# A change to a kernel

A Trainium2 kernel in raw Bass. Each change is traced through the code before it is run; then its result is given, and at the end why.

## The inputs

The reference program's inputs, by name, type and shape:

~~~text
x: float32 [16, 128, 128]
ctx_1024: float32 [16, 128, 128]
fside_BxS2_0: float32 [16, 128]
itok_BxS2_0_7: int32 [16, 128]
mask_BxS2_bf0: bool [16, 128]
L0_attn_w_qkv: float32 [128, 384]
L0_attn_w_out: float32 [128, 128]
L0_xattn_Wq: float32 [128, 128]
L0_xattn_Wk_b: float32 [8, 128, 128]
L0_xattn_Wv_b: float32 [8, 128, 128]
L0_xattn_Wo: float32 [128, 128]
L0_xattn_bo: float32 [128]
L0_ffn_in_proj_w: float32 [384, 128]
L0_ffn_in_proj_b: float32 [384]
L0_ffn_out_proj_w: float32 [128, 128]
L0_ffn_out_proj_b: float32 [128]
L0_ffn_ln1_g: float32 [128]
L0_ffn_ln1_b: float32 [128]
L0_ffn_ln2_g: float32 [128]
L0_ffn_ln2_b: float32 [128]
L0_ffn_wg: float32 [128, 8]
L0_ffn_w1: float32 [8, 128, 512]
L0_ffn_b1: float32 [8, 512]
L0_ffn_w2: float32 [8, 512, 128]
L0_ffn_b2: float32 [8, 128]
~~~

## The kernel

This version passes the check below. Parts that the changes do not touch are left out, as marked.

~~~python
import numpy as np
import concourse.bass as bass
from concourse import mybir
from contextlib import ExitStack
B, S, D = 16, 128, 128
H, HD = 16, 8
NBUCKET = 8
MH, MHD = 4, 32
E, FF = 8, 512
CAP = B * S // E
EPS = 1e-5
MASKED = float(2 ** 100)
QUADS = 4
T = 2 * B
PERIODS = range(-4, T + 6)
Y0_STATS, Y0_ROWS, Y0_TURN = 20, 21, 22
def live(t):
    return 0 <= t < T
SORT_TILES = 23
SORT_GROUP = 4
SORT_GROUPS = 6
SORT_FROM = 6
def sort_group(p):
    return p - SORT_FROM if 0 <= p - SORT_FROM < SORT_GROUPS else None
def tiles_of(i):
    return range(SORT_GROUP * i, min(SORT_GROUP * (i + 1), SORT_TILES))
def decoder_kernel(nc, x, ctx, fside, fsideT, itokT, pad, padT, w_qkv, w_out, wq, wkv, wo, bo,
# ... lines 28 to 31 left out
    ALU, ACT, AX = mybir.AluOpType, mybir.ActivationFunctionType, mybir.AxisListType
    FC = FF // 128
    nloads = [0]
    NPOS = S // B
    st = ExitStack()
    with st:
        def sb(name, shape, dt=f32):
            return st.enter_context(nc.sbuf_tensor(name, shape, dt))
        def sem(name):
            return st.enter_context(nc.semaphore(name))
        w_qkv_sb = sb("w_qkv_sb", [128, 3 * D])
        w_out_sb = sb("w_out_sb", [128, 2, D])
# ... lines 44 to 56 left out
        ident = sb("ident", [128, 128])
# ... lines 58 to 60 left out
        before = sb("before", [128, 128], bf16)
# ... lines 62 to 89 left out
        xn = sb("xn", [128, D])
        xnT = sb("xnT", [128, S])
# ... lines 92 to 103 left out
        ofT = sb("ofT", [128, S])
# ... lines 105 to 122 left out
        earlier = room[:, 6132:6196].rearrange("p (e f) -> p e f", e=NBUCKET)
# ... lines 124 to 145 left out
        def over_wkv(n, *dims):
            used[0] += n
            part = spare[:, used[0] - n:used[0]]
            return part.rearrange("p (a b) -> p a b", b=dims[0]) if dims else part
# ... lines 150 to 159 left out
        pick_bf = sb("pick_bf", [128, B, E], bf16)
        def kblk(rows, g, n):
            half = (kv_sb[rows, :, :].rearrange("p b n -> p (b n)"),
                    w1t_sb[rows, :, :, :].rearrange("p a b c -> p (a b c)"))[g // 8]\
                .rearrange("p (g j s) -> p g j s", g=B // 2, j=MH)
            return half[:, g % 8:g % 8 + n]
        ps = st.enter_context(nc.psum_tensor("ps", [128, 8, 512], f32))
        bank = [ps[:, i, :] for i in range(8)]
# ... lines 168 to 190 left out
        def bcast(v):
            return v.unsqueeze(2).broadcast_to([128, B, E])
        def group(g):
            return slice(32 * g, 32 * g + 32)
        def v_slots(t):
            pairs = vaug[:, t % 4, :, :].rearrange("p h c -> p (h c)").rearrange("p (m c) -> p m c", c=64)
            return bass.AP(pairs.tensor, pairs.offset, [list(pairs.ap[0]), [64, H // 2], [48, 2], [1, HD]])
        def keysT(t):
            return qk_sb[:, t % 4, 1, :]
        @block.sync
        def _(sp):
# ... lines 202 to 204 left out
            sp.dma_start(x_sb[:, 4:B, :], x[4:B].rearrange("b s d -> s b d")).then_inc(s["x_rest_in"], 16)
            sp.dma_start(w_out_sb[:, 0, :], w_out).then_inc(s["attn_w_in"], 16)
            sp.dma_start(ctx_sb[:, :, :], ctx.rearrange("b s d -> s b d")).then_inc(s["ctx_in"], 16)
            sp.wait_ge(s["zeros_ready"], 1)
# ... lines 209 to 214 left out
            sp.dma_start(wq_sb[:, :], wq).then_inc(s["xw_in"], 16)
            sp.dma_start(w_out_sb[:, 1, :], wo).then_inc(s["xw_in"], 16)
            sp.dma_start(bo_rows[:, :], bo.partition_broadcast(128)).then_inc(s["xw_in"], 16)
            loads = [(w1t_sb[:, :, :, :], w1t.rearrange("e (c p) d -> p e c d", p=128)),
# ... lines 219 to 230 left out
            def bucket_weights(i):
                for t in tiles_of(i):
                    e = sp.value_load(tile_bucket[0:1, t:t + 1], min_val=0, max_val=NBUCKET - 1)
                    sp.dma_start(wkv_sb[:, t % 8, :], wkv[bass.ds(e, 1), :, :].rearrange("o d n -> d (o n)"))\
                      .then_inc(wkv_in[i % 2], 16)
            def masks_to_rows(i):
                sp.wait_ge(s["xmask_ready"], 4 * i + 4)
                sp.wait_ge(s["xmaskT_ready"], 4 * i + 4)
                for a in range(2):
                    sp.dma_start(mask_rows[a, :, 4 * i:4 * i + 4, :], both_masks[:, a, 4 * i:4 * i + 4, :])\
                      .then_inc(s["masks_out"], 16)
            def masks_by_group(i):
                sp.wait_ge(s["masks_out"], 32 * i + 32)
                if i == 3:
                    for g in range(QUADS):
                        sp.wait_ge(sT_done[g], B + 4)
                for a in range(2):
                    rows = mask_rows[a, :, 4 * i:4 * i + 4, :].rearrange("(c r) b k -> r c (b k)", r=32)
                    for g in range(QUADS):
                        sp.dma_start(masks[i][group(g), a].rearrange("r c b k -> r c (b k)"), rows)\
                          .then_inc(masks_in[i], 16)
# ... lines 252 to 255 left out
            rows = ctx_sorted.rearrange("(t p) d -> p t d", p=128)
            sp.dma_start(srt[:, 0:SORT_GROUP, :], rows[:, 0:SORT_GROUP]).then_inc(s["sorted_in"], 16)
            sp.dma_start(srt[:, SORT_GROUP:SORT_TILES, :], rows[:, SORT_GROUP:]).then_inc(s["sorted_rest_in"], 16)
            for i in range(SORT_GROUPS):
                n = len(tiles_of(i))
                sp.wait_ge(s["kvs_copied"], 2 * i + 2)
                rows = kv_sorted[512 * i:512 * i + 128 * n].rearrange("(t p) n -> p t n", p=128)
                sp.dma_start(rows, kv_stage[:, i % 2, 0:n, :]).then_inc(kvs_stored[i % 2], 16)
                if i + 2 < SORT_GROUPS:
                    bucket_weights(i + 2)
# ... lines 266 to 283 left out
        def _(dve):
# ... lines 285 to 294 left out
            def negative_pick():
                dve.wait_ge(s["consts_in"], 48)
                dve.tensor_copy(negsel[:, :, :], heads[:, 1, :].unsqueeze(2).broadcast_to([128, QUADS, S]))\
                   .then_inc(s["ones_ready"], 1)
            def scale_wq():
                dve.wait_ge(s["wqkv_in"], 16)
                dve.tensor_scalar(w_qkv_sb[:, 0:D], w_qkv_sb[:, 0:D], HD ** -0.5, None, ALU.mult)\
                   .then_inc(s["wq_ready"], 1)
            def norm_stats(t):
                if t == 0:
                    dve.wait_ge(s["x_in"], 16)
                if t == 1:
                    dve.wait_ge(s["x_more_in"], 16)
                if t == 4:
                    dve.wait_ge(s["x_rest_in"], 16)
                if t >= B:
                    dve.wait_ge(s["resid_done"], t - B + 1)
                dve.bn_stats(stats[:, :], x_sb[:, t % B, :]).then_inc(s["bn_step"], 1)
            def norm_aggregate(t):
                dve.wait_ge(s["bn_step"], 2 * t + 1)
                if t >= 1:
                    dve.wait_ge(s["xn_ready"], t)
                dve.bn_aggr(mv[:, :], stats[:, :]).then_inc(s["bn_step"], 1)
            def norm_variance(t):
                dve.wait_ge(s["bn_step"], 2 * t + 2)
                if t >= 1:
                    dve.wait_ge(s["pow_done"], t)
                dve.tensor_scalar(veps[:, :], mv[:, 1:2], EPS, None, ALU.add).then_inc(s["veps_ready"], 1)
            def norm_rows(t):
                dve.wait_ge(s["pow_done"], t + 1)
                if t >= 1:
                    dve.wait_ge(s["xT_done"], t)
                dve.tensor_scalar(xn[:, :], x_sb[:, t % B, :], mv[:, 0:1], rstd[:, :],
                                  ALU.subtract, ALU.mult).then_inc(s["xn_ready"], 1)
            def spread(dst, rows):
                return dve.tensor_tensor(dst, rows.unsqueeze(1).broadcast_to([128, QUADS, S]),
                                         heads[:, 0, :].unsqueeze(2).broadcast_to([128, QUADS, S]), ALU.mult)
            def keys_by_head(t):
                if t == 0:
                    dve.wait_ge(s["consts_in"], 48)
                dve.wait_ge(s["qk_copied"], t + 1)
                if t >= 2:
                    dve.wait_ge(s["s_low"], 2 * t - 2)
                    dve.wait_ge(s["s_high"], 2 * t - 2)
                spread(kTm[:, t % 2, :, :], keysT(t)).then_inc(s["kTm_ready"], 1)
            def queries_by_head(t):
                dve.wait_ge(s["qk_copied"], t + 1)
                if t >= 2:
                    for g in range(QUADS):
                        dve.wait_ge(sT_done[g], t - 1)
                spread(qTm[:, t % 2, :, :], qk_sb[:, t % 4, 0, :]).then_inc(s["qTm_ready"], 1)
            def maxima(t):
                m4 = m_pad[:, :].rearrange("p (g c) -> p g c", c=32)
                if t >= 1:
                    dve.wait_ge(s["mT_done"], t)
                dve.wait_ge(s["s_low"], 2 * t + 2)
                dve.tensor_reduce(m4[:, 0:2, 0:QUADS], ps[:, 0:2, :].rearrange("p g (j k) -> p g j k", j=QUADS),
                                  AX.X, ALU.max).then_inc(s["max_low"], 1)
                dve.wait_ge(s["s_high"], 2 * t + 2)
                dve.tensor_reduce(m4[:, 2:4, 0:QUADS], ps[:, 2:4, :].rearrange("p g (j k) -> p g j k", j=QUADS),
                                  AX.X, ALU.max).then_inc(s["max_high"], 1)
            def divide(t):
                dve.wait_ge(s["oTT_done"], t + 1)
                o16 = bank[3][:, 0:2 * S].rearrange("p (h c) -> p h c", c=16)
                dve.reciprocal(rden[:, :], o16[:, :, HD]).then_inc(s["den_done"], 1)
                dve.wait_ge(s["den_done"], t + 1)
                if t >= 2:
                    dve.wait_ge(s["fT_done"], t - 1)
                dve.tensor_tensor(o_sb[:, t % 2, :].rearrange("p (h d) -> p h d", d=HD), o16[:, :, 0:HD],
                                  rden[:, :].unsqueeze(2).broadcast_to([128, H, HD]),
                                  ALU.mult).then_inc(s["o_ready"], 1)
            def residual(t):
                if t >= B:
                    dve.wait_ge(s["bo_added"], t - B + 1)
                dve.wait_ge(s["proj_done"], t + 1)
                rows = x_sb[:, t % B, :]
                dve.tensor_tensor(rows, rows, bank[2][:, 128:256], ALU.add).then_inc(s["resid_done"], 1)
            def bucket_hots():
                dve.wait_ge(s["sort_in"], 48)
                dve.tensor_copy(itok_f, itokT_i[:, :]).then_inc(s["sort_step"], 1)
                dve.wait_ge(s["sort_step"], 1)
                dve.tensor_tensor(hotT, itok_f.unsqueeze(2).broadcast_to([128, B, NBUCKET]),
                                  bucket_no.unsqueeze(1).broadcast_to([128, B, NBUCKET]), ALU.is_equal)\
                   .then_inc(s["counting"], 1)
                dve.wait_ge(s["counting"], 1)
                dve.tensor_reduce(over[:, :, 0], hotT.rearrange("p b e -> p e b"), AX.X, ALU.add)\
                   .then_inc(s["sort_step"], 1)
                dve.wait_ge(s["sort_step"], 2)
                dve.tensor_copy(bucket_sums, over[:, :, 0]).then_inc(s["counting"], 1)
            def bucket_slots():
                done = [2]
                def settle(ins):
                    done[0] += 1
                    ins.then_inc(s["sort_step"], 1)
                    dve.wait_ge(s["sort_step"], done[0])
                dve.wait_ge(s["counts_copied"], 1)
                settle(dve.tensor_tensor(over, counted[:, 128:136].unsqueeze(2).broadcast_to([128, NBUCKET, 16]),
                                         steps_of_128.unsqueeze(1).broadcast_to([128, NBUCKET, 16]), ALU.is_gt))
                settle(dve.tensor_reduce(ntiles, over, AX.X, ALU.add))
                settle(dve.tensor_tensor(earlier, ntiles.unsqueeze(1).broadcast_to([128, NBUCKET, NBUCKET]),
                                         before_e, ALU.mult))
                settle(dve.tensor_reduce(first, earlier, AX.X, ALU.add))
                settle(dve.tensor_tensor(beyond, first, ntiles, ALU.add))
                settle(dve.tensor_scalar(first, first, 128.0, None, ALU.mult))
                settle(dve.tensor_tensor(spot, counted[:, 0:128].rearrange("p (b e) -> p b e", e=NBUCKET),
                                         first.unsqueeze(1).broadcast_to([128, B, NBUCKET]), ALU.add))
                settle(dve.tensor_tensor(spot, spot, hotT, ALU.mult))
                settle(dve.tensor_reduce(slot_f, spot, AX.X, ALU.add))
                dve.tensor_copy(slot_i[:, :], slot_f).then_inc(s["slots_ready"], 1)
                settle(dve.tensor_tensor(passed, beyond.unsqueeze(1).broadcast_to([128, 24, NBUCKET]),
                                         tile_no.unsqueeze(2).broadcast_to([128, 24, NBUCKET]), ALU.is_le))
                settle(dve.tensor_reduce(bucket_f, passed, AX.X, ALU.add))
                dve.tensor_scalar(tile_bucket[:, :], bucket_f, float(NBUCKET - 1), None, ALU.min)\
                   .then_inc(s["buckets_ready"], 1)
            def pad_masks():
                dve.wait_ge(s["times_in"], 64)
                dve.tensor_scalar(negpad, pad_words[:, :, :].bitcast(mybir.dt.uint8), MASKED, -MASKED,
                                  ALU.mult, ALU.add).then_inc(s["negpad_ready"], 1)
                dve.tensor_scalar(negpadT[:, :], padT_words[:, :].bitcast(mybir.dt.uint8), MASKED, -MASKED,
                                  ALU.mult, ALU.add).then_inc(s["negpad_ready"], 1)
                dve.wait_ge(s["negpad_ready"], 2)
            def cross_masks(b):
                dve.scalar_tensor_tensor(xmask[:, b, :], tk[:, b, :], tq[:, b:b + 1], negpad[:, b, :],
                                         ALU.is_le, ALU.mult).then_inc(s["xmask_ready"], 1)
                dve.tensor_scalar(xmaskT[:, b, :], tk[:, b, :], tq[:, b:b + 1], negpadT[:, b:b + 1],
                                  ALU.is_ge, ALU.mult).then_inc(s["xmaskT_ready"], 1)
            def y0_stats(b):
                dve.wait_ge(s["resid_done"], B + b + 1)
                dve.bn_stats(st16[:, b, :], x_sb[:, b, :]).then_inc(s["st_step"], 1)
            def y0_variance(b):
                dve.wait_ge(s["st_step"], b + 1)
                dve.bn_aggr(mv16[:, b, :], st16[:, b, :]).then_inc(s["mv_step"], 1)
                dve.wait_ge(s["mv_step"], b + 1)
                dve.tensor_scalar(ve16[:, b:b + 1], mv16[:, b:b + 1, 1], EPS, None, ALU.add)\
                    .then_inc(s["ve_ready"], 1)
            def y0_rows(b):
                dve.wait_ge(s["rs_ready"], b + 1)
                dve.tensor_scalar(y0[:, b, :], x_sb[:, b, :], mv16[:, b, 0:1], rs16[:, b:b + 1],
                                  ALU.subtract, ALU.mult).then_inc(s["y0_ready"], 1)
            for p in PERIODS:
                if p == -1:
# ... lines 436 to 439 left out
                    norm_rows(3)
                if live(p + 1):
                    maxima(p + 1)
                if live(p + 2) and p != -1:
                    keys_by_head(p + 2)
                if live(p + 4) and p != -1:
# ... lines 446 to 485 left out
            for i in range(4):
# ... lines 487 to 489 left out
                for j in range(MH - 1):
                    rows = slice(MHD * j, MHD * (j + 1))
                    dve.tensor_scalar(kblk(rows, 4 * i, 4)[:, :, j, :], quad[2 * (i % 2) + 1][rows],
                                      inb_col[rows, 1:2], None, ALU.add).then_inc(s["k_ready"], 1)
            def mha_sum(n):
                dve.wait_ge(s["f_exped"], n + 1)
                dve.tensor_reduce(dsum[:, n, :], p_sb[:, (n // 4) % 2, n % 4, :, :], AX.X, ALU.add)\
                    .then_inc(s["f_sum"], 1)
                dve.wait_ge(s["f_sum"], n + 1)
                dve.reciprocal(drec[:, n, :], dsum[:, n, :]).then_inc(s["f_drec"], 1)
# ... lines 500 to 506 left out
            def z_stats(b, k):
                dve.wait_ge(s["z_ready"], B * k + b + 1)
                dve.bn_stats(st16[:, b, :], z16[:, b, :]).then_inc(s["st_step"], 1)
            def pair_variance(b, k):
                dve.wait_ge(s["st_step"], B * (k + 1) + b + 1)
                for a in (b - 1, b):
                    dve.bn_aggr(mv16[:, a, :], st16[:, a, :]).then_inc(s["mv_step"], 1)
                dve.wait_ge(s["mv_step"], B * (k + 1) + b + 1)
                dve.tensor_scalar(ve16[:, b - 1:b + 1], mv16[:, b - 1:b + 1, 1], EPS, None, ALU.add)\
                    .then_inc(s["ve_ready"], 1)
            def z_scaled(b, k, scale):
                dve.wait_ge(s["mv_step"], B * (k + 1) + b + 1)
                dve.scalar_tensor_tensor(z16[:, b, :], z16[:, b, :], mv16[:, b, 0:1], scale, ALU.subtract, ALU.mult)\
                   .then_inc(s["w_ready"], 1)
            def z_rows(b, k, bias, dst, done):
                dve.wait_ge(s["rs_ready"], B + k * (B // 2) + b // 2 + 1)
                dve.wait_ge(s["w_ready"], B * k + b + 1)
                dve.scalar_tensor_tensor(dst[:, b, :], z16[:, b, :], rs16[:, b:b + 1], bias, ALU.mult, ALU.add)\
                   .then_inc(s[done], 1)
# ... lines 526 to 541 left out
            def route(ins):
                routed[0] += 1
                ins.then_inc(s["route_step"], 1)
                dve.wait_ge(s["route_step"], routed[0])
# ... lines 546 to 562 left out
            for m in range(B + 5):
# ... lines 564 to 572 left out
                if 0 <= b < B:
                    dve.wait_ge(s["ffn_done"], b + 1)
                    dve.scalar_tensor_tensor(z16[:, b, :], bank[4 + b % 4][:, 0:D], gate[:, b:b + 1], y1[:, b, :],
                                             ALU.mult, ALU.add).then_inc(s["z_ready"], 1)
                if m >= 5:
                    z_rows(m - 5, 1, x_sb[:, m - 5, :], y0, "out_rows")
# ... lines 579 to 585 left out
        def _(pool):
            pool.wait_ge(s["ones_ready"], 2)
            def norm_power(t):
                pool.wait_ge(s["veps_ready"], t + 1)
                if t >= 1:
                    pool.wait_ge(s["xn_ready"], t)
                pool.tensor_tensor(rstd[:, :], veps[:, :], minus_half[:, :], ALU.pow)\
                    .then_inc(s["pow_done"], 1)
            def scatter_ctx(b):
                if b == 0:
                    pool.wait_ge(s["ctx_in"], 16)
                    pool.wait_ge(s["zero_rows"], 16)
                    pool.wait_ge(s["slots_ready"], 1)
                pool.indirect_dma_start(ctx_sorted[:, :], bass.IndirectOffsetOnAxis(slot_i[:, b:b + 1], 0),
                                        ctx_sb[:, b, :], None).then_inc(s["scattered"], 16)
            def gather_kv(b):
                if b == 0:
                    for done in kvs_stored:
                        pool.wait_ge(done, 8 * SORT_GROUPS)
                pool.indirect_dma_start(kv_sb[:, b, :], None, kv_sorted[:, :],
                                        bass.IndirectOffsetOnAxis(slot_i[:, b:b + 1], 0)).then_inc(kv_in[b // 2], 16)
            def v_place(t):
                pool.wait_ge(kv_in[(t - B) // 2], 32)
                pool.wait_ge(s["pv_done"], t - 2)
                pool.tensor_copy(v_slots(t), kv_sb[:, t - B, D:2 * D].rearrange("p (m w d) -> p m w d", w=2, d=HD))\
                    .then_inc(s["v_placed"], 1)
            def add_bo(t):
                if t == B:
                    pool.wait_ge(s["xw_in"], 48)
                pool.wait_ge(s["xn_ready"], t + 1)
                rows = x_sb[:, t % B, :]
                pool.tensor_tensor(rows, rows, bo_rows[:, :], ALU.add).then_inc(s["bo_added"], 1)
            def y0_power(b):
                pool.wait_ge(s["ve_ready"], b + 1)
                pool.tensor_tensor(rs16[:, b:b + 1], ve16[:, b:b + 1], half16[:, b:b + 1], ALU.pow)\
                    .then_inc(s["rs_ready"], 1)
            for p in PERIODS:
                if live(p + 4):
                    norm_power(p + 4)
                if 0 <= p - Y0_STATS < B:
                    y0_power(p - Y0_STATS)
                if 0 <= p < 5:
                    for b in range(3 * p + min(p, 1), 3 * p + 4):
                        scatter_ctx(b)
                if SORT_FROM + SORT_GROUPS <= p < SORT_FROM + SORT_GROUPS + 8:
# ... lines 631 to 644 left out
            pool.tensor_tensor(x_sb[:, :, :], x_sb[:, :, :], ln_rows[:, 3, :].unsqueeze(1).broadcast_to([128, B, D]),
                               ALU.add).then_inc(s["xb_ready"], 1)
            pool.wait_ge(s["f_xT_done"], B)
            pool.tensor_tensor(y0, y0, ob_rows[:, :].unsqueeze(1).broadcast_to([128, B, D]), ALU.add)\
                .then_inc(s["y0_biased"], 1)
            for n in range(B):
# ... lines 651 to 653 left out
                                   ALU.mult)\
                    .then_inc(s["f_divided"], 1)
            def powers(k):
                for i in range(B // 2):
                    pool.wait_ge(s["ve_ready"], B + k * (B // 2) + i + 1)
                    pool.tensor_tensor(rs16[:, 2 * i:2 * i + 2], ve16[:, 2 * i:2 * i + 2], half16[:, 0:2], ALU.pow)\
                        .then_inc(s["rs_ready"], 1)
            powers(0)
            pool.wait_ge(s["crep_copied"], 1)
            pool.wait_ge(s["f_pT_done"], B)
            pool.tensor_tensor(cblk, crep[:, :].unsqueeze(1).broadcast_to([128, B, D]),
                               batchof[:, :].unsqueeze(2).broadcast_to([128, B, D]), ALU.mult)\
                                   .then_inc(s["cblk_ready"], 1)
            powers(1)
        @block.scalar
        def _(act):
            def turn_xn(t):
                act.wait_ge(s["xT_done"], t + 1)
                if t >= 4:
                    act.wait_ge(s["pv_done"], t - 3)
                if t >= 1:
                    act.wait_ge(s["qkv_done"], t)
                act.copy(xnT[:, :], bank[6 if t == 2 else 1][:, 256:384]).then_inc(s["xnT_copied"], 1)
            def turn_max(t):
                act.wait_ge(s["mT_done"], t + 1)
                if t >= 1:
                    for g in range(QUADS):
                        act.wait_ge(sT_done[g], t)
                act.copy(mT[:, :], bank[0][:, 0:128]).then_inc(s["mT_copied"], 1)
            def turn_heads(t):
                act.wait_ge(s["fT_done"], t + 1)
                if t >= 1:
                    act.wait_ge(s["proj_done"], t)
                act.copy(ofT[:, :], bank[2][:, 0:128]).then_inc(s["fT_copied"], 1)
            def exp_group(t, g):
                act.wait_ge(sT_done[g], t + 1)
                if g == 0 and t >= 2:
                    act.wait_ge(s["pv_done"], t - 1)
                act.activation(pT[:, t % 2, g, :, :], quad[4 + g], ACT.Exp).then_inc(s["exped"], 1)
            def copy_heads(t):
                act.wait_ge(s["pv_done"], t + 1)
                if t >= 2:
                    act.wait_ge(s["oTT_done"], t - 1)
                act.copy(oT[:, t % 2, :], bank[1][:, 0:2 * S]).then_inc(s["oT_copied"], 1)
            def copy_qk(t):
                act.wait_ge(s["qkv_done"], t + 1)
                if t >= 4:
                    act.wait_ge(s["qTm_ready"], t - 3)
                    act.wait_ge(s["kTm_ready"], t - 3)
                act.copy(qk_sb[:, t % 4, :, :], bank[5][:, 0:2 * S].rearrange("p (a k) -> p a k", a=2))\
                   .then_inc(s["qk_copied"], 1)
            def place_v(t):
                if t == 0:
                    act.wait_ge(s["ones_ready"], 7)
                if t >= 4:
                    act.wait_ge(s["pv_done"], t - 3)
                act.copy(v_slots(t), bank[5][:, 2 * S:3 * S].rearrange("p (m w d) -> p m w d", w=2, d=HD))\
                   .then_inc(s["v_copied"], 1)
            def copy_counts():
                act.wait_ge(s["counts_done"], 1)
                act.copy(counted, bank[7][:, 0:136]).then_inc(s["counts_copied"], 1)
            def copy_sorted(i):
                n = len(tiles_of(i))
                act.wait_ge(s["srtT_done"], i + 1)
                if i >= 1:
                    act.wait_ge(s["kvs_done"], 2 * i)
                act.copy(srtT[:, 0:n, :], quad[4][:, 0:n, :]).then_inc(s["srtT_copied"], 1)
            def kvs_copy(i):
                if i >= 2:
                    act.wait_ge(kvs_stored[i % 2], 16 * (i // 2))
                act.wait_ge(s["kvs_done"], 2 * i + 1)
                act.copy(kv_stage[:, i % 2, 0:2, :], bank[6].rearrange("p (t n) -> p t n", t=2))\
                   .then_inc(s["kvs_copied"], 1)
                act.wait_ge(s["kvs_done"], 2 * i + 2)
                n = len(tiles_of(i)) - 2
                act.copy(kv_stage[:, i % 2, 2:2 + n, :], bank[7].rearrange("p (t n) -> p t n", t=2)[:, 0:n])\
                   .then_inc(s["kvs_copied"], 1)
            def expert_copy(i):
                act.wait_ge(s["m_done"], i + 1)
                act.copy(mexp[:, 2 * i:2 * i + 2, :], quad[7][:, 0:2, :]).then_inc(s["m_copied"], 1)
            def y0T_copy(b):
                act.wait_ge(s["f_xT_done"], b + 1)
                act.copy(y0T.rearrange("p g (b j) -> p g b j", j=NPOS)[:, :, b, :],
                         bank[4][:, 0:128].rearrange("p (g j) -> p g j", j=NPOS)).then_inc(s["f_xT_copied"], 1)
            act.dma_start(ident[:, :], c_ident).then_inc(s["ident_in"], 16)
            act.dma_start(itokT_i[:, :], itokT).then_inc(s["sort_in"], 16)
            act.dma_start(sort_c[:, :], c_sort).then_inc(s["sort_in"], 16)
            act.dma_start(before[:, :], c_before).then_inc(s["sort_in"], 16)
            act.dma_start(heads[:, :, :], c_heads).then_inc(s["consts_in"], 16)
            act.dma_start(causal[:, :, :, :], c_causal).then_inc(s["consts_in"], 16)
            act.dma_start(ident_bf[:, :], c_ident_bf).then_inc(s["consts_in"], 16)
            for p in PERIODS:
                if live(p):
                    exp_group(p, 0)
                    exp_group(p, 1)
                if live(p - 1):
                    copy_heads(p - 1)
                if live(p - 3):
                    turn_heads(p - 3)
                if live(p + 3) and p != -1:
                    turn_xn(p + 3)
                if live(p + 1):
                    turn_max(p + 1)
                if sort_group(p) is not None:
                    copy_sorted(sort_group(p))
                if live(p):
                    exp_group(p, 2)
                    exp_group(p, 3)
                if live(p + 3) and p != -1:
                    copy_qk(p + 3)
                    if p + 3 < B:
                        place_v(p + 3)
                if p == -2:
                    copy_counts()
                    turn_xn(2)
                    copy_qk(2)
                    place_v(2)
                if sort_group(p) is not None:
                    kvs_copy(sort_group(p))
# ... lines 773 to 778 left out
            for i in range(4):
                act.wait_ge(s["qk_done"], 2 * i + 1)
                act.activation(qT[:, 4 * i:4 * i + 4, :], quad[2 * (i % 2)], ACT.Identity, bias=inb_col[:, 0:1])\
                   .then_inc(s["qT_ready"], 1)
                rows = slice(MHD * (MH - 1), MHD * MH)
                act.wait_ge(s["qk_done"], 2 * i + 2)
                if i % 2 == 0:
                    act.wait_ge(s["kblk_zeroed"], i // 2 + 1)
                act.activation(kblk(rows, 4 * i, 4)[:, :, MH - 1, :], quad[2 * (i % 2) + 1][rows], ACT.Identity,
                               bias=inb_col[rows, 1:2]).then_inc(s["k_last_ready"], 1)
                act.wait_ge(s["v_done"], i + 1)
                act.copy(vM[:, 4 * i:4 * i + 4, :], quad[4 + i]).then_inc(s["v_ready"], 1)
            for m in range(B + 4):
                if m < B:
# ... lines 793 to 798 left out
                if 0 <= n < B:
                    act.wait_ge(s["f_pT_done"], n + 1)
                    if n >= 8:
                        act.wait_ge(s["f_pv_done"], n - 7)
                    act.copy(pT[:, (n // 4) % 2, n % 4, :, :], quad[4 + n % 2]).then_inc(s["f_pT_copied"], 1)
                n = m - 4
                if n >= 0 and n % 4 == 3:
                    i = n // 4
                    act.wait_ge(s["f_pv_done"], n + 1)
# ... lines 808 to 811 left out
            for b in range(B):
                act.wait_ge(s["y1T_done"], b + 1)
                act.copy(y1T[:, b, :], bank[4 + b % 2][:, 0:128]).then_inc(s["y1T_copied"], 1)
                if b in (1, 9):
                    half = b // 9
                    act.wait_ge(s["cb_done"], half + 1)
                    act.copy(b1w2[0:E, 4 * half:4 * half + 4, :], quad[7 - 4 * half][0:E])\
                        .then_inc(s["b1w2_ready"], 1)
                if b == 12:
                    act.wait_ge(s["crep_done"], 1)
                    act.copy(crep[:, :], bank[7][:, 0:128]).then_inc(s["crep_copied"], 1)
            act.wait_ge(s["shifted"], 1)
            act.activation(lg[:, :, :], r_a[:, :, :], ACT.Exp).then_inc(s["gexp_ready"], 1)
            act.wait_ge(s["keptT_done"], 1)
            act.copy(keptT_bf[:, :], bank[4][:, 0:128]).then_inc(s["keptT_copied"], 1)
            act.copy(keptT[:, :], bank[4][:, 0:128]).then_inc(s["keptT_copied"], 1)
        @block.tensor
        def _(pe):
            pe.wait_ge(s["ident_in"], 16)
            def turn_max(t):
                pe.wait_ge(s["max_low"], t + 1)
                pe.wait_ge(s["max_high"], t + 1)
                pe.transpose(bank[0][:, 0:128], m_pad[:, :], ident[:, :]).then_inc(s["mT_done"], 1)
            def turn_xn(t):
                pe.wait_ge(s["xn_ready"], t + 1)
                if t >= 3:
                    pe.wait_ge(s["max_low"], t - 1)
                elif t == 1:
                    pe.wait_ge(s["xnT_copied"], t)
                pe.transpose(bank[6 if t == 2 else 1][:, 256:384], xn[:, :], ident[:, :]).then_inc(s["xT_done"], 1)
            def turn_o(t):
                pe.wait_ge(s["oT_copied"], t + 1)
                pe.wait_ge(s["max_high"], min(t + 4, T))
                if t >= 1:
                    pe.wait_ge(s["o_ready"], t)
                for i in range(2):
                    mm = pe.transpose(bank[3][:, S * i:S * (i + 1)], oT[:, t % 2, S * i:S * (i + 1)], ident[:, :])
                mm.then_inc(s["oTT_done"], 1)
            def turn_heads(t):
                pe.wait_ge(s["o_ready"], t + 1)
                if t >= 1:
                    pe.wait_ge(s["resid_done"], t)
                pe.transpose(bank[2][:, 0:128], o_sb[:, t % 2, :], ident[:, :]).then_inc(s["fT_done"], 1)
            def causal_tiles(first, side):
                for c in range(QUADS):
                    for g in range(QUADS):
                        pe.matmul(quad[first + g][32 * c:32 * c + 32], ident_bf[group(g), group(g)],
                                  causal[group(g), side, c, :].unsqueeze(1).broadcast_to([32, QUADS, S]),
                                  start=True, stop=False, skip_group_check=True)
            def cross_tiles(first, side, b):
                for c in range(QUADS):
                    for g in range(QUADS):
                        pe.matmul(quad[first + g][32 * c:32 * c + 32], ident_bf[group(g), group(g)],
                                  masks[b // 4][group(g), side, c, b % 4, :].unsqueeze(1).broadcast_to([32, QUADS, S]),
                                  start=True, stop=False, skip_group_check=True)
            def scores_by_key(t):
                pe.wait_ge(s["qTm_ready"], t + 1)
                if t >= 1:
                    pe.wait_ge(s["exped"], 4 * t)
                if sort_group(t - 1) is not None:
                    pe.wait_ge(s["srtT_copied"], sort_group(t - 1) + 1)
                pe.wait_ge(s["qk_copied"], min(t + 3, T))
                pe.wait_ge(s["v_copied"], min(t + 3, B))
                if t == 0:
                    pe.wait_ge(s["counts_copied"], 1)
                if sort_group(t - 1) is not None:
                    pe.wait_ge(s["kvs_copied"], 2 * sort_group(t - 1) + 2)
                if t > T - 3:
                    pe.wait_ge(s["m_copied"], t - (T - 3))
                if t > Y0_TURN:
                    pe.wait_ge(s["f_xT_copied"], t - Y0_TURN)
                if t < B:
                    causal_tiles(4, 1)
                else:
                    cross_tiles(4, 1, t - B)
                for g in range(QUADS):
                    pe.matmul(quad[4 + g], keysT(t)[group(g)], qTm[group(g), t % 2, :, :],
                              start=False, stop=False, skip_group_check=True)
            def less_max(t):
                pe.wait_ge(s["mT_copied"], t + 1)
                if t == 0:
                    pe.wait_ge(s["ones_ready"], 8)
                for j in range(QUADS):
                    for g in range(QUADS):
                        mm = pe.matmul(quad[4 + g][:, j, :], negsel[group(g), j, :], mT[group(g), :],
                                       start=False, stop=True, skip_group_check=True)
                        if j == QUADS - 1:
                            mm.then_inc(sT_done[g], 1)
            def scores_by_query(t):
                pe.wait_ge(s["kTm_ready"], t + 1)
                if t == 0:
                    pe.wait_ge(s["consts_in"], 48)
                if t >= B:
                    pe.wait_ge(masks_in[(t - B) // 4], 128)
                for g in (0, 1, 3, 2):
                    if g == 0 and t >= 1:
                        pe.wait_ge(s["mT_copied"], t)
                    if g == 1:
                        pe.wait_ge(s["xnT_copied"], min(t + 2, T))
                        if t >= 3:
                            pe.wait_ge(s["oT_copied"], t - 2)
                    if g == 3 and t >= 4:
                        pe.wait_ge(s["o_ready"], t - 3)
                    if g == 2 and t >= 5:
                        pe.wait_ge(s["resid_done"], t - 4)
                if t < B:
                    causal_tiles(0, 0)
                else:
                    cross_tiles(0, 0, t - B)
                for g in range(QUADS):
                    pe.matmul(quad[g], qk_sb[group(g), t % 4, 0, :], kTm[group(g), t % 2, :, :],
                              start=False, stop=True, skip_group_check=True)\
                      .then_inc(s["s_low" if g < 2 else "s_high"], 1)
            def weighted_sum(t):
                pe.wait_ge(s["max_low"], min(t + 3, T))
                pe.wait_ge(s["exped"], 4 * t + 4)
                if t < B:
                    pe.wait_ge(s["v_copied"], t + 1)
                else:
                    pe.wait_ge(s["v_placed"], t - B + 1)
                if t >= 1:
                    pe.wait_ge(s["oT_copied"], t)
                for i in range(2):
                    for w in range(2):
                        for c in range(QUADS):
                            h = 8 * i + 2 * c + w
                            mm = pe.matmul(quad[1][32 * c:32 * c + 32, i, :], vaug[:, t % 4, h, :],
                                           pT[:, t % 2, h // 4, h % 4, :], start=(w == 0), stop=(w == 1),
                                           skip_group_check=True)
                mm.then_inc(s["pv_done"], 1)
            def project_qkv(t):
                pe.wait_ge(s["xnT_copied"], t + 1)
                if t >= 3:
                    pe.wait_ge(s["exped"], 4 * (t - 3) + 2)
                elif t >= 1:
                    pe.wait_ge(s["qk_copied"], t)
                    pe.wait_ge(s["v_copied"], t)
                if t % B == 0:
                    pe.wait_ge(s["wq_ready"], t // B + 1)
                if t < B:
                    for a in range(2):
                        pe.matmul(quad[5][:, a, :], w_qkv_sb[:, a * D:(a + 1) * D], xnT[:, :], start=True, stop=True)
                    mm = pe.matmul(quad[5][:, 2, :], xnT[:, :], w_qkv_sb[:, 2 * D:3 * D], start=True, stop=True)
                else:
                    pe.matmul(quad[5][:, 0, :], wq_sb[:, :], xnT[:, :], start=True, stop=True)
                    pe.wait_ge(kv_in[(t - B) // 2], 32)
                    mm = pe.transpose(quad[5][:, 1, :], kv_sb[:, t - B, 0:D], ident[:, :])
                mm.then_inc(s["qkv_done"], 1)
            def project_out(t):
                pe.wait_ge(s["fT_copied"], t + 1)
                if t == 0:
                    pe.wait_ge(s["attn_w_in"], 16)
                if t == B:
                    pe.wait_ge(s["xw_in"], 48)
                pe.matmul(bank[2][:, 128:256], ofT[:, :], w_out_sb[:, t // B, :], start=True, stop=True)\
                  .then_inc(s["proj_done"], 1)
            def count_buckets():
                pe.wait_ge(s["counting"], 2)
                pe.wait_ge(s["sort_in"], 48)
                pe.wait_ge(s["ones_ready"], 3)
                hots = hotT.rearrange("p b e -> p (b e)")
                pe.matmul(bank[7][:, 0:128], before[:, :], hots, start=True, stop=False, skip_group_check=True)
                for k in range(1, B):
                    pe.matmul(bank[7][:, k * NBUCKET:128], ones_bf[:, :], hots[:, 0:128 - k * NBUCKET],
                              start=False, stop=(k == B - 1), skip_group_check=True)
                pe.matmul(bank[7][:, 128:136], ones_bf[:, :], bucket_sums, start=True, stop=True,
                          skip_group_check=True).then_inc(s["counts_done"], 1)
            def turn_sorted(i):
                if i == 0:
                    pe.wait_ge(s["sorted_in"], 16)
                if i == 1:
                    pe.wait_ge(s["sorted_rest_in"], 16)
                pe.wait_ge(s["exped"], 4 * (i + SORT_FROM) + 1)
                for a, t in enumerate(tiles_of(i)):
                    mm = pe.transpose(quad[4][:, a, :], srt[:, t, :], ident[:, :])
                mm.then_inc(s["srtT_done"], 1)
            def sorted_kv(i, p):
                pe.wait_ge(s["srtT_copied"], i + 1)
                tiles = tiles_of(i)
                pe.wait_ge(wkv_in[i % 2], 16 * sum(len(tiles_of(n)) for n in range(i % 2, i + 1, 2)))
                for a, t in enumerate(tiles):
                    if a % 2 == 0:
                        pe.wait_ge(s["exped"], 4 * p + 3 + a // 2)
                    mm = pe.matmul(bank[6 + a // 2][:, (a % 2) * 2 * D:(a % 2 + 1) * 2 * D], srtT[:, a, :],
                                   wkv_sb[:, t % 8, :], start=True, stop=True)
                    if a % 2 or t == SORT_TILES - 1:
                        mm.then_inc(s["kvs_done"], 1)
            def experts(i, p):
                if i == 0:
                    pe.wait_ge(s["ffn_w_in"], 16 * nloads[0])
                else:
                    pe.wait_ge(s["m_copied"], i)
                pe.wait_ge(s["exped"], min(4 * p + 4, 4 * T))
                for e in range(2 * i, 2 * i + 2):
                    for c in range(FC):
                        mm = pe.matmul(quad[7][:, e % 2, :], w1t_sb[:, e, c, :], w2_sb[:, e, c, :],
                                       start=(c == 0), stop=(c == FC - 1))
                mm.then_inc(s["m_done"], 1)
            def y0T_turn(b, p):
                pe.wait_ge(s["y0_ready"], b + 1)
                pe.wait_ge(s["exped"], min(4 * p + 1, 4 * T))
                if b >= 1:
                    pe.wait_ge(s["f_xT_copied"], b)
                pe.transpose(bank[4][:, 0:128], y0[:, b, :], ident[:, :]).then_inc(s["f_xT_done"], 1)
            for p in PERIODS:
                if live(p):
                    scores_by_key(p)
                    less_max(p)
                if live(p + 3) and p != -1:
                    turn_xn(p + 3)
                if live(p - 1):
                    weighted_sum(p - 1)
                if live(p - 2):
                    turn_o(p - 2)
                if live(p - 3):
                    turn_heads(p - 3)
                if live(p + 1):
                    turn_max(p + 1)
                if sort_group(p) is not None:
                    turn_sorted(sort_group(p))
                if live(p - 3):
                    project_out(p - 3)
                if live(p + 3) and p != -1:
                    project_qkv(p + 3)
                if p == -2:
                    count_buckets()
                    turn_xn(2)
                if sort_group(p) is not None:
                    sorted_kv(sort_group(p), p)
                if T - 3 <= p < T + 1:
                    experts(p - (T - 3), p)
                if 0 <= p - Y0_TURN < B:
                    y0T_turn(p - Y0_TURN, p)
                if live(p + 2):
                    scores_by_query(p + 2)
                if p == -2:
                    project_qkv(2)
            pe.wait_ge(s["f_xT_copied"], B)
            pe.wait_ge(s["m_copied"], 4)
            pe.wait_ge(s["w_ffq_ready"], 2)
            pe.wait_ge(s["oT_copied"], T)
            pe.wait_ge(s["resid_done"], T)
            pe.wait_ge(s["o_ready"], T)
            pe.wait_ge(s["mT_copied"], T)
            pe.wait_ge(s["exped"], 4 * T)
            for i in range(4):
                if i >= 2:
# ... lines 1059 to 1061 left out
                for a in range(2):
                    pe.matmul(bank[2 * (i % 2) + a], inw_sb[:, a * D:(a + 1) * D], y0T[:, 4 * i:4 * i + 4, :],
                              start=True, stop=True).then_inc(s["qk_done"], 1)
                for g in range(4 * i, 4 * i + 4):
                    mm = pe.matmul(quad[4 + i][:, g % 4, :], y0T[:, g, :], inw_sb[:, 2 * D:3 * D],
                                   start=True, stop=True)
                mm.then_inc(s["v_done"], 1)
            pe.wait_ge(s["qT_ready"], 4)
# ... lines 1070 to 1072 left out
            for m in range(B + 4):
                if m < B:
                    if m >= 4:
                        pe.wait_ge(s["f_exped"], m - 3)
                    pe.matmul(quad[m % 4], ident_bf[:, :], samepos[:, :].unsqueeze(1).broadcast_to([128, QUADS, 128]),
                              start=True, stop=False, skip_group_check=True)
                    pe.matmul(quad[m % 4], qT[:, m, :], kblk(slice(0, 128), m, 1)[:, 0], start=False, stop=True,
                              skip_group_check=True).then_inc(s["f_s_done"], 1)
                n = m - 3
                if 0 <= n < B:
# ... lines 1083 to 1085 left out
                    for r in range(QUADS):
                        mm = pe.transpose(quad[4 + n % 2][:, r, :], p_sb[:, (n // 4) % 2, n % 4, r, :], ident[:, :])
                    mm.then_inc(s["f_pT_done"], 1)
                n = m - 4
                if n >= 0:
# ... lines 1091 to 1094 left out
                    for j in range(MH):
                        mm = pe.matmul(quad[6 + i % 2][MHD * j:MHD * (j + 1), n % 4, :],
                                       vM[:, n, MHD * j:MHD * (j + 1)], pT[:, i % 2, n % 4, j, :],
                                       start=True, stop=True, skip_group_check=True)
                    mm.then_inc(s["f_pv_done"], 1)
            pe.wait_ge(s["aT_ready"], 4)
            for m in range(B + 6):
                if m < B:
                    if m >= 3:
                        pe.wait_ge(s["z_ready"], m - 2)
                    pe.matmul(bank[m % 3][:, 0:D], aT[:, m, :], ow_sb[:, :], start=True, stop=True)\
                      .then_inc(s["f_proj_done"], 1)
                if m % 2 == 0 and m < 4 * FC:
                    half, c = divmod(m // 2, FC)
                    mm = pe.matmul(quad[7 - 4 * half][0:E], b1t_sb[:, c, :], w2_sb[:, 4 * half:4 * half + 4, c, :],
# ... lines 1110 to 1120 left out
                if 0 <= b < B:
                    if b >= 2:
                        pe.wait_ge(s["y1T_copied"], b - 1)
                    pe.wait_ge(s["y1_ready"], b + 1)
                    pe.transpose(bank[4 + b % 2][:, 0:128], y1[:, b, :], ident[:, :]).then_inc(s["y1T_done"], 1)
                b = m - 6
                if b >= 0:
# ... lines 1128 to 1163 left out
def kernel(**inputs):
# ... lines 1165 to 1213 left out
    rows = _np.eye(E)[:, None, None, :] * _np.eye(E)[:, :, None, None]
    rows = _np.concatenate([rows, rows.sum(axis=1, keepdims=True)], axis=1)
# ... lines 1216 to 1218 left out
    args = {k: nc.dram_tensor(k, v.shape, _mybir.dt.from_np(v.dtype), kind="ExternalInput").ap()
            for k, v in arrays.items()}
    out = nc.dram_tensor("out", (B, S, D), _mybir.dt.float32, kind="ExternalOutput").ap()
    ctx_sorted = nc.dram_tensor("ctx_sorted", (SORT_TILES * S, D), _mybir.dt.float32, kind="Internal").ap()
    kv_sorted = nc.dram_tensor("kv_sorted", (SORT_TILES * S, 2 * D), _mybir.dt.float32, kind="Internal").ap()
    mask_rows = nc.dram_tensor("mask_rows", (2, S, B, S), _mybir.dt.bfloat16, kind="Internal").ap()
# ... lines 1225 to 1228 left out
~~~

## The check

Each version is built for the chip and then run in the instruction-level simulator with its race detector on. The run must end, and the outputs must be finite and agree with the reference within bounds. A version can fail by a data race, a semaphore race, a deadlock, NaN or inf, wrong values, a read of memory that it has not written, or a refusal by the build. The simulator fills memory that was never written with NaN and refuses most reads of bytes that still belong to an earlier tile.

## Change 1, to the kernel above

~~~diff
--- before.py
+++ after.py
@@ -368,7 +368,7 @@
                     dve.wait_ge(s["bo_added"], t - B + 1)
                 dve.wait_ge(s["proj_done"], t + 1)
                 rows = x_sb[:, t % B, :]
-                dve.tensor_tensor(rows, rows, bank[2][:, 128:256], ALU.add).then_inc(s["resid_done"], 1)
+                dve.tensor_tensor(rows, rows, bank[5][:, 384:512], ALU.add).then_inc(s["resid_done"], 1)
             def bucket_hots():
                 dve.wait_ge(s["sort_in"], 48)
                 dve.tensor_copy(itok_f, itokT_i[:, :]).then_inc(s["sort_step"], 1)
@@ -669,11 +669,9 @@
         def _(act):
             def turn_xn(t):
                 act.wait_ge(s["xT_done"], t + 1)
-                if t >= 4:
-                    act.wait_ge(s["pv_done"], t - 3)
                 if t >= 1:
                     act.wait_ge(s["qkv_done"], t)
-                act.copy(xnT[:, :], bank[6 if t == 2 else 1][:, 256:384]).then_inc(s["xnT_copied"], 1)
+                act.copy(xnT[:, :], bank[6 if t == 2 else 0][:, 128:256]).then_inc(s["xnT_copied"], 1)
             def turn_max(t):
                 act.wait_ge(s["mT_done"], t + 1)
                 if t >= 1:
@@ -697,6 +695,8 @@
                 act.copy(oT[:, t % 2, :], bank[1][:, 0:2 * S]).then_inc(s["oT_copied"], 1)
             def copy_qk(t):
                 act.wait_ge(s["qkv_done"], t + 1)
+                if t >= 6:
+                    act.wait_ge(s["proj_done"], t - 5)
                 if t >= 4:
                     act.wait_ge(s["qTm_ready"], t - 3)
                     act.wait_ge(s["kTm_ready"], t - 3)
@@ -745,13 +745,14 @@
             for p in PERIODS:
                 if live(p):
                     exp_group(p, 0)
+                if live(p + 3) and p != -1:
+                    turn_xn(p + 3)
+                if live(p):
                     exp_group(p, 1)
                 if live(p - 1):
                     copy_heads(p - 1)
                 if live(p - 3):
                     turn_heads(p - 3)
-                if live(p + 3) and p != -1:
-                    turn_xn(p + 3)
                 if live(p + 1):
                     turn_max(p + 1)
                 if sort_group(p) is not None:
@@ -831,6 +832,7 @@
             def turn_max(t):
                 pe.wait_ge(s["max_low"], t + 1)
                 pe.wait_ge(s["max_high"], t + 1)
+                pe.wait_ge(s["xnT_copied"], min(t + 3, T))
                 pe.transpose(bank[0][:, 0:128], m_pad[:, :], ident[:, :]).then_inc(s["mT_done"], 1)
             def turn_xn(t):
                 pe.wait_ge(s["xn_ready"], t + 1)
@@ -838,7 +840,7 @@
                     pe.wait_ge(s["max_low"], t - 1)
                 elif t == 1:
                     pe.wait_ge(s["xnT_copied"], t)
-                pe.transpose(bank[6 if t == 2 else 1][:, 256:384], xn[:, :], ident[:, :]).then_inc(s["xT_done"], 1)
+                pe.transpose(bank[6 if t == 2 else 0][:, 128:256], xn[:, :], ident[:, :]).then_inc(s["xT_done"], 1)
             def turn_o(t):
                 pe.wait_ge(s["oT_copied"], t + 1)
                 pe.wait_ge(s["max_high"], min(t + 4, T))
@@ -850,7 +852,7 @@
             def turn_heads(t):
                 pe.wait_ge(s["o_ready"], t + 1)
                 if t >= 1:
-                    pe.wait_ge(s["resid_done"], t)
+                    pe.wait_ge(s["fT_copied"], t)
                 pe.transpose(bank[2][:, 0:128], o_sb[:, t % 2, :], ident[:, :]).then_inc(s["fT_done"], 1)
             def causal_tiles(first, side):
                 for c in range(QUADS):
@@ -870,6 +872,8 @@
                     pe.wait_ge(s["exped"], 4 * t)
                 if sort_group(t - 1) is not None:
                     pe.wait_ge(s["srtT_copied"], sort_group(t - 1) + 1)
+                if t >= 4:
+                    pe.wait_ge(s["resid_done"], t - 3)
                 pe.wait_ge(s["qk_copied"], min(t + 3, T))
                 pe.wait_ge(s["v_copied"], min(t + 3, B))
                 if t == 0:
@@ -905,15 +909,14 @@
                     pe.wait_ge(masks_in[(t - B) // 4], 128)
                 for g in (0, 1, 3, 2):
                     if g == 0 and t >= 1:
+                        pe.wait_ge(s["xnT_copied"], min(t + 2, T))
                         pe.wait_ge(s["mT_copied"], t)
-                    if g == 1:
-                        pe.wait_ge(s["xnT_copied"], min(t + 2, T))
-                        if t >= 3:
-                            pe.wait_ge(s["oT_copied"], t - 2)
+                    if g == 1 and t >= 3:
+                        pe.wait_ge(s["oT_copied"], t - 2)
                     if g == 3 and t >= 4:
                         pe.wait_ge(s["o_ready"], t - 3)
                     if g == 2 and t >= 5:
-                        pe.wait_ge(s["resid_done"], t - 4)
+                        pe.wait_ge(s["fT_copied"], t - 4)
                 if t < B:
                     causal_tiles(0, 0)
                 else:
@@ -963,7 +966,10 @@
                     pe.wait_ge(s["attn_w_in"], 16)
                 if t == B:
                     pe.wait_ge(s["xw_in"], 48)
-                pe.matmul(bank[2][:, 128:256], ofT[:, :], w_out_sb[:, t // B, :], start=True, stop=True)\
+                pe.wait_ge(s["exped"], min(4 * t + 14, 4 * T))
+                if t >= 1:
+                    pe.wait_ge(s["resid_done"], t)
+                pe.matmul(bank[5][:, 384:512], ofT[:, :], w_out_sb[:, t // B, :], start=True, stop=True)\
                   .then_inc(s["proj_done"], 1)
             def count_buckets():
                 pe.wait_ge(s["counting"], 2)
@@ -1029,10 +1035,10 @@
                     turn_max(p + 1)
                 if sort_group(p) is not None:
                     turn_sorted(sort_group(p))
+                if live(p + 3) and p != -1:
+                    project_qkv(p + 3)
                 if live(p - 3):
                     project_out(p - 3)
-                if live(p + 3) and p != -1:
-                    project_qkv(p + 3)
                 if p == -2:
                     count_buckets()
                     turn_xn(2)
~~~

### Trace

1. The diff, hunk by hunk.
 - DVE `residual`: source moves from `bank[2][:, 128:256]` to `bank[5][:, 384:512]`.
 - ACT `turn_xn`: the `pv_done` wait goes; source becomes bank 0, columns 128:256 (bank 6 for t = 2).
 - ACT `copy_qk`: gains `proj_done >= t-5` for t >= 6.
 - ACT loop: `turn_xn(p+3)` moves between `exp_group(p,0)` and `exp_group(p,1)`.
 - PE `turn_max`: gains `xnT_copied >= min(t+3,T)`.
 - PE `turn_xn`: destination moves to bank 0.
 - PE `turn_heads`: waits `fT_copied` instead of `resid_done`.
 - PE `scores_by_key`: gains `resid_done >= t-3` for t >= 4.
 - PE `scores_by_query`: the `xnT_copied` wait moves under `g == 0 and t >= 1`; bank 2 waits on `fT_copied`.
 - PE `project_out`: writes bank 5, columns 384:512, with new waits on `exped` and `resid_done`.
 - PE loop: `project_qkv(p+3)` now precedes `project_out(p-3)`.

2. Bank 5 layout. `project_qkv` writes `quad[5][:, 0..2, :]`, columns 0:384. The projection takes 384:512, so the bytes are disjoint and each matmul stays in one bank. `start=True` clears the whole bank's written-bits, but the qkv matmuls each start and stop alone and have nothing left to accumulate. The next `scores_by_key` begins with `start=True` tiles. The values survive.

3. Does `project_out` write bank 5 while ACT still reads scores? Period p has t = p-3, so the wait is `exped >= 4(p-3)+14 = 4p+2`, meaning `exp_group(p,1)` has finished. At p=3 that is 14; at p=20 it is 82. At p=34 the minimum gives 128 = 4T. Bank 5 is exactly the g=1 bank, so the count fits.

4. Does ACT read q/k/v during the projection write? `copy_qk(p+3)` needs `proj_done >= p-2`, the count that `project_out(p-3)` reaches. At p=3, t=6 needs 1; at p=28, t=31 needs 26. For t < 6 no projection has been issued in that period. `place_v` follows on ACT's FIFO. PE write and ACT read are kept apart by `act.wait_ge(s["proj_done"], t - 5)`.

5. PE writes against the DVE read of bank 5. `scores_by_key(t)` waits `resid_done >= t-3`: at t=4 that is 1, covering residual 0, whose projection came in period 3. `project_qkv(p+3)` follows that wait in PE order, so residual p-4 is done. `project_out(t)` itself waits `resid_done >= t`. At the tail, `resid_done >= T` precedes bank 5's reuse by `quad[4 + i]`. All closed.

6. Is DVE's read ordered against ACT's read of the same bank? `residual(p-3)` waits `proj_done >= p-2`; `copy_qk(p+3)` waits the same number. Neither printed wait orders one after the other, on the same partitions, at columns 384:512 and 0:256. No bytes are written, so this is no data race on memory. The Trainium skill's PSUM page, however, counts simultaneous ScalarE and VectorE reads of one bank and quadrant as a collision on the chip. Whether the check's detector flags read against read is not shown. DVE lines 446 to 485, which might add an order, are left out. This stays open as a possible B.

7. Bank 0 as the xn transpose target. Period p: PE `turn_xn(p+3)` waits `max_low >= p+2`, so DVE has finished `maxima(p+1)` on banks 0 and 1. `turn_max(p+1)` then waits `xnT_copied >= p+4`, after ACT has emptied columns 128:256. `scores_by_query(p+2)` waits `xnT_copied >= p+4` and `mT_copied >= p+2` before its first tile. The next `turn_xn` comes after those scores and their maxima.

8. Start of the schedule: t=0 no longer waits `xnT_copied >= 2` in `scores_by_query`. In period -2, PE runs `turn_xn(1)` into bank 0, then `project_qkv(1)`, which waits `xnT_copied >= 2`, and only later `scores_by_query(0)`. The removed wait is covered on the same queue. `turn_xn(2)` goes to bank 6. In period -1, `turn_max(0)` asks for 3, supplied by `turn_xn(2)` from period -2. t=1 starts after `xnT_copied >= 1`. The first trips hold.

9. Removed `pv_done` in ACT `turn_xn`. It separated ACT's bank 1 read from PE's weighted sum; the read is now in bank 0. The `xnT` reuse is still guarded by `qkv_done >= t`, and `place_v` and `exp_group` carry their own `pv_done` waits.

10. Bank 2 now holds only `turn_heads` output beside scores. `turn_heads(t)` waits `fT_copied >= t`; `scores_by_query(p+2)` waits `fT_copied >= p-2`, covering `turn_heads(p-3)`. The transpose follows `turn_o`, whose `max_high >= p+2` ends DVE's bank 2 read. `o_sb` is still held by `fT_done`, and `ofT` by `proj_done`.

11. Does the ACT reorder make a cycle? `exp_group(p,1)` now sits behind `turn_xn(p+3)`, which needs `xT_done >= p+4`. PE issues that transpose right after `less_max(p)`, needing `xn_ready >= p+4` and `max_low >= p+2`, both fed by work of period p-1. PE needs `exped >= 4p+2` only later, in `project_qkv`. ACT's `copy_qk(p+3)` needs `project_out(p-3)`, which needs ACT's earlier `turn_heads(p-3)` and `exp_group(p,1)`. No loop there.

12. Does the PE reorder make one? `project_out(p-3)` now stands behind `project_qkv(p+3)`. For t=16, p=13, that needs `wq_ready >= 2` and `kv_in[0] >= 32`. The gathers depend on group 5, copied in period 11, not on projection 10. The second increment of `wq_ready` is left out. DVE's residual p-3 is demanded by `scores_by_key(p+1)`, later than the old demand in `scores_by_query(p+2)`. `norm_stats(t)` for t >= 16 needs residual t-16, long done. Printed lines show no cycle.

13. Operand rules: `residual` has one PSUM input and SBUF otherwise, legal for VectorE. ACT reads fp32 PSUM. The new waits use semaphores with one incrementing engine each (`exped` ACT, `proj_done` PE, `resid_done` DVE, `xnT_copied` and `fT_copied` ACT), so thresholds cannot be met by a foreign increment.

14. Weighing. Bytes, written-bits and PE-against-reader bank use are ordered throughout. The riskiest new access is the projection in bank 5, closed by `exped >= 4t+14`, `proj_done >= t-5` and `resid_done >= t-3`. The remaining doubt is the ACT/DVE read pair of step 6, then the unseen DVE order. The forecast is a pass, with a bank conflict as the main alternative.

Verdict before the run: it passes the check (chance of passing: 62 in 100).

### Result

The version failed with a data race.

~~~text
PsumBankConflict: PSUM bank conflict (core 0): Activation READ(ps) and the earlier DVE READ(ps) both use PSUM bank 5, partitions 0-31, and nothing orders them: the earlier instruction is DVE instruction #83 and engine Activation is only synchronized with DVE instructions through #76.
Prior Instruction I-693 : DVE TensorTensor wait:S[proj_done]>=1 out=[dt.float32@x_sb_set:[[2048, 128], [1, 128]]] in=[dt.float32@x_sb_set:[[2048, 128], [1, 128]], dt.float32@ps_set+2944:[[4096, 128], [1, 128]]] op=AluOpType.add  update:S[resid_done]++1
Current Instruction I-2825 : ACT TensorCopy wait:S[kTm_ready]>=3 out=[dt.float32@qk_sb_set+512:[[1024, 128], [1, 256]]] in=[dt.float32@ps_set+2560:[[4096, 128], [1, 256]]]  update:S[qk_copied]++1
~~~

## Trying a fix

Step 6 found it: DVE #83 (I-693, `proj_done` 1) is `residual(0)`; I-2825 (`kTm_ready` 3) is `copy_qk(6)`, both reading bank 5. The added `proj_done` wait admits both. ACT must wait for residual `t - 6`; `place_v` then follows in its queue.

~~~diff
--- before.py
+++ after.py
@@ -697,5 +697,5 @@
                 act.wait_ge(s["qkv_done"], t + 1)
                 if t >= 6:
-                    act.wait_ge(s["proj_done"], t - 5)
+                    act.wait_ge(s["resid_done"], t - 5)
                 if t >= 4:
                     act.wait_ge(s["qTm_ready"], t - 3)
~~~

`resid_done >= t - 5` ends residual `t - 6` before ACT reads bank 5, and that residual already waits for its projection. The risk is a cycle through unseen DVE order. The kernel's old `scores_by_query` wait put residual p-3 before `maxima(p + 2)`, hence before `keys_by_head(p + 3)`, which needs this copy; `queries_by_head(p + 3)` comes later still. A hidden second conflict remains possible, but a pass is likely. Chance of passing: 86 in 100.

The patched version passed the check.

The pass confirms that `act.wait_ge(s["resid_done"], t - 5)` supplies the missing order without a deadlock in the check; the patched version was not run on a chip. The patch cures the fault and keeps the change's bank layout. It gives up any overlap of `residual(t - 6)` with `copy_qk(t)`, an overlap that bank 5 does not allow. The try's statement that `queries_by_head(p + 3)` comes later still rests on left-out DVE lines: its call is not printed, and the pass shows only that the check met no deadlock.

## Why change 1 failed

The deciding rule is the Trainium skill's PSUM page: two engines on one bank and quadrant collide, reads against reads included, with wrong data and an error. Before the change, `residual` read bank 2, where PE `turn_heads` waited `resid_done` before refilling the columns that ACT copies, and `residual` waited for a projection made from that copy. A chip would be harmed whenever the reads overlap (this kernel: not run).

The trace in hindsight. Step 6 found the exact pair but left it open because "Whether the check's detector flags read against read is not shown", and step 14 discounted it and forecast a pass. The check's text indeed does not say so. But the PSUM page that step 6 itself cites counts a ScalarE read with a VectorE read as a collision, and disjoint columns do not help, so the unordered pair was already a fault of the change and should have decided the forecast.

Step 14 also listed `proj_done >= t-5` among the lines that close the new bank 5 access. That line orders PE's write before ACT's read, as step 4 says, but does nothing for DVE's read. Putting t = 6 into it gives 1, the same threshold as `dve.wait_ge(s["proj_done"], t + 1)` at t = 0, which shows two readers released together. The patched version waits for the second reader instead. The counts in steps 3, 5, 7 and 8 recount correctly.

To carry over. When a change moves a matmul result into a PSUM bank that another engine also reads, check every pair of reading engines on that bank and quadrant. A shared wait on the producer's semaphore does not order VectorE's read against ScalarE's, and disjoint columns do not separate them.
